# Extra PE warm-up matmuls in the attention prologue: two new placements of keep_warm, with their target banks and waits

A Trainium2 kernel in raw Bass, reviewed for correctness before it was run.

## The reference

~~~python
import numpy as np
import jax
import jax.numpy as jnp
def _softmax(x, axis=-1):
    return jax.nn.softmax(x, axis=axis)
def _gelu(x):
    return jax.nn.gelu(x, approximate=True)
def _silu(x):
    return jax.nn.silu(x)
def _sigmoid(x):
    return jax.nn.sigmoid(x)
def _layernorm(x, axis=-1, eps=1e-05):
    m = jnp.mean(x, axis=axis, keepdims=True)
    v = jnp.var(x, axis=axis, keepdims=True)
    return (x - m) / jnp.sqrt(v + eps)
def _scatter_add(tgt, idx, src, axis=0):
    return tgt.at[idx].add(src)
def _segment_sum(src, seg, n):
    return jax.ops.segment_sum(src, seg, n)
kernel_name = 'mk_xattn_ffn_d1_seqx_r4_129f37'
def setup_inputs(seed: int=0):
    np.random.seed(seed)
    _w = jnp.asarray
    def _rec_inputs():
        import jax
        import jax.numpy as jnp
        _rk = jax.random.key(seed)
        x = 7.22e-05 + 1 * jax.random.normal(jax.random.fold_in(_rk, 1), (4, 512, 512), jnp.float32)
        _lenS = 512 - jax.random.randint(jax.random.fold_in(_rk, 7), (4,), 0, max(1, 512 // 4) + 1, jnp.int32)
        _lenS2 = 512 - jax.random.randint(jax.random.fold_in(_rk, 8), (4,), 0, max(1, 512 // 4) + 1, jnp.int32)
        _ctx_1024P = jax.random.normal(jax.random.fold_in(_rk, 11), (4, 16, 256), jnp.float32)
        _ctx_1024c = jax.random.dirichlet(jax.random.fold_in(_rk, 511), 0.3 * jnp.ones((16,), jnp.float32), (4, 512))
        _ctx_1024t = jnp.einsum('bsk,bkd->bsd', _ctx_1024c, _ctx_1024P)
        _ctx_1024t = _ctx_1024t * jax.lax.rsqrt(jnp.mean(jnp.square(_ctx_1024t)) + 1e-12) * 0.953939
        ctx_1024 = 2.81802e-05 + 1.00001 * (_ctx_1024t + 0.3 * jax.random.normal(jax.random.fold_in(_rk, 611), (4, 512, 256), jnp.float32))
        return (x, ctx_1024)
    x, ctx_1024 = _rec_inputs()
    def _L0_xattn_setup():
        import jax, jax.numpy as jnp
        import numpy as np
        key = jax.random.key(seed)
        ks = jax.random.split(key, 6)
        B, L, N, C, D = (8, 128, 512, 256, 128)
        return {'teacher_logits': jax.random.normal(ks[0], (B, L, N), dtype=jnp.float32), 'teacher_features': jax.random.normal(ks[1], (B, N, C), dtype=jnp.float32), 'Wq': jax.random.normal(ks[2], (D, C), dtype=jnp.float32) * (1.0 / np.sqrt(C)), 'bq': jnp.zeros((D,), dtype=jnp.float32), 'Wk': jax.random.normal(ks[3], (D, C), dtype=jnp.float32) * (1.0 / np.sqrt(C)), 'bk': jnp.zeros((D,), dtype=jnp.float32)}
    _L0_xattn_all = _L0_xattn_setup()
    _L0_xattn_in = {k: v for k, v in _L0_xattn_all.items() if k in ('Wq', 'bq', 'Wk', 'bk')}
    del _L0_xattn_all
    def _L0_ffn_setup():
        import jax, jax.numpy as jnp
        import numpy as np
        HIDDEN = 512
        INTER = 2048
        COMPRESSION = 128.9
        def _n_ctrl(out_size, in_size):
            return max(16, int(out_size * in_size / COMPRESSION))
        def _catmull_rom_grid(n_ctrl, n_samples):
            t = np.linspace(0.0, n_ctrl - 1.0, n_samples, dtype=np.float64)
            i = np.clip(np.floor(t).astype(np.int64), 0, n_ctrl - 2)
            f = (t - i).astype(np.float32)
            idx = np.stack([np.clip(i + k, 0, n_ctrl - 1) for k in (-1, 0, 1, 2)], axis=0)
            return (jnp.asarray(idx.astype(np.int32)), jnp.asarray(f))
        def spline_reconstruct(control_points, out_size, in_size):
            n = out_size * in_size
            idx, f = _catmull_rom_grid(control_points.shape[0], n)
            p0, p1, p2, p3 = (control_points[idx[0]], control_points[idx[1]], control_points[idx[2]], control_points[idx[3]])
            f2 = f * f
            f3 = f2 * f
            w = 0.5 * (2.0 * p1 + (p2 - p0) * f + (2.0 * p0 - 5.0 * p1 + 4.0 * p2 - p3) * f2 + (3.0 * p1 - p0 - 3.0 * p2 + p3) * f3)
            return w.reshape(out_size, in_size)
        key = jax.random.key(seed)
        k0, k1, k2, k3 = jax.random.split(key, 4)
        hidden_states = jax.random.normal(k0, (4, 512, HIDDEN), dtype=jnp.float32)
        gate_cp = jax.random.normal(k1, (_n_ctrl(INTER, HIDDEN),), dtype=jnp.float32) * 0.02
        up_cp = jax.random.normal(k2, (_n_ctrl(INTER, HIDDEN),), dtype=jnp.float32) * 0.02
        down_cp = jax.random.normal(k3, (_n_ctrl(HIDDEN, INTER),), dtype=jnp.float32) * 0.02
        return {'hidden_states': hidden_states, 'gate_cp': gate_cp, 'up_cp': up_cp, 'down_cp': down_cp}
    _L0_ffn_all = _L0_ffn_setup()
    _L0_ffn_in = {k: v for k, v in _L0_ffn_all.items() if k in ('gate_cp', 'up_cp', 'down_cp')}
    del _L0_ffn_all
    return {'x': x, 'ctx_1024': ctx_1024, 'L0_xattn_Wq': _L0_xattn_in['Wq'], 'L0_xattn_bq': _L0_xattn_in['bq'], 'L0_xattn_Wk': _L0_xattn_in['Wk'], 'L0_xattn_bk': _L0_xattn_in['bk'], 'L0_ffn_gate_cp': _L0_ffn_in['gate_cp'], 'L0_ffn_up_cp': _L0_ffn_in['up_cp'], 'L0_ffn_down_cp': _L0_ffn_in['down_cp']}
def reference(x, ctx_1024, L0_xattn_Wq, L0_xattn_bq, L0_xattn_Wk, L0_xattn_bk, L0_ffn_gate_cp, L0_ffn_up_cp, L0_ffn_down_cp):
    import jax
    import jax.numpy as jnp
    def _L0_xattn_ref(teacher_logits, teacher_features, Wq, bq, Wk, bk):
        import jax, jax.numpy as jnp
        import numpy as np
        query = jnp.einsum('bnc,dc->bnd', teacher_features, Wq) + bq
        key = jnp.einsum('bnc,dc->bnd', teacher_features, Wk) + bk
        energy = jnp.einsum('bnd,bmd->bnm', query, key)
        attention = jax.nn.softmax(energy, axis=-1)
        x_m = jnp.einsum('bln,bmn->blm', teacher_logits, attention)
        return x_m
    def _L0_ffn_ref(hidden_states, gate_cp, up_cp, down_cp):
        import jax, jax.numpy as jnp
        import numpy as np
        HIDDEN = 512
        INTER = 2048
        COMPRESSION = 128.9
        def _n_ctrl(out_size, in_size):
            return max(16, int(out_size * in_size / COMPRESSION))
        def _catmull_rom_grid(n_ctrl, n_samples):
            t = np.linspace(0.0, n_ctrl - 1.0, n_samples, dtype=np.float64)
            i = np.clip(np.floor(t).astype(np.int64), 0, n_ctrl - 2)
            f = (t - i).astype(np.float32)
            idx = np.stack([np.clip(i + k, 0, n_ctrl - 1) for k in (-1, 0, 1, 2)], axis=0)
            return (jnp.asarray(idx.astype(np.int32)), jnp.asarray(f))
        def spline_reconstruct(control_points, out_size, in_size):
            n = out_size * in_size
            idx, f = _catmull_rom_grid(control_points.shape[0], n)
            p0, p1, p2, p3 = (control_points[idx[0]], control_points[idx[1]], control_points[idx[2]], control_points[idx[3]])
            f2 = f * f
            f3 = f2 * f
            w = 0.5 * (2.0 * p1 + (p2 - p0) * f + (2.0 * p0 - 5.0 * p1 + 4.0 * p2 - p3) * f2 + (3.0 * p1 - p0 - 3.0 * p2 + p3) * f3)
            return w.reshape(out_size, in_size)
        gate_w = spline_reconstruct(gate_cp, INTER, HIDDEN)
        up_w = spline_reconstruct(up_cp, INTER, HIDDEN)
        down_w = spline_reconstruct(down_cp, HIDDEN, INTER)
        gate = jnp.einsum('bsh,ih->bsi', hidden_states, gate_w)
        up = jnp.einsum('bsh,ih->bsi', hidden_states, up_w)
        inter = jax.nn.silu(gate) * up
        return jnp.einsum('bsi,hi->bsh', inter, down_w)
    x = x + _L0_xattn_ref(_layernorm(x, axis=-1), ctx_1024, L0_xattn_Wq, L0_xattn_bq, L0_xattn_Wk, L0_xattn_bk)
    x = x + _L0_ffn_ref(_layernorm(x, axis=-1), L0_ffn_gate_cp, L0_ffn_up_cp, L0_ffn_down_cp)
    return x
_drawn_inputs = setup_inputs
def setup_inputs(seed=0):
    import zlib
    import numpy as np
    out = dict(_drawn_inputs(seed))
    spreads = {'L0_xattn_bq': (0.0, 0.1), 'L0_xattn_bk': (0.0, 0.1)}
    factors = {}
    for name, (base, spread) in spreads.items():
        noise = np.random.default_rng([zlib.crc32(name.encode()), seed]).standard_normal(out[name].shape)
        drawn = base * np.exp(spread * noise) if base else spread * noise
        out[name] = jnp.asarray(drawn.astype(out[name].dtype))
    for name, factor in factors.items():
        out[name] = (out[name] * factor).astype(out[name].dtype)
    return out
~~~

## The kernel before

This version passed the check below.

Parts that the change does not touch are left out, as marked.

~~~python
import numpy as np
import concourse.bass as bass
from concourse import mybir
from contextlib import ExitStack
BF16 = mybir.dt.np(mybir.dt.bfloat16)
B, TOK, HID, CTX, DK, INTER = 4, 512, 512, 256, 128, 2048
NCTRL = int(INTER * HID / 128.9)
STEP = (NCTRL - 1) / (INTER * HID - 1)
PERIOD = 1 / STEP
P = 128
NT = HID // P
CLS = 4
MT = INTER // P
G_NODES = 4 * CLS + 1
G_FN = 2 * G_NODES
G_K = 3 * G_FN
TAPS = 8
POWERS = 4
WROWS = TAPS * POWERS
D_EDGES = (0, 32, 64, 94, 130, 164, 196, 227, 262, 292, 327, 355, 387, 421, 453, 485, 521, 552, 582, 617, 650, 685,
           714, 744, 781, 814, 845, 878, 911, 942, 978, 1008, 1040, 1073, 1108, 1136, 1171, 1205, 1237, 1268, 1300,
           1331, 1364, 1398, 1431, 1465, 1492, 1527, 1564, 1593, 1625, 1660, 1694, 1722, 1757, 1791, 1824, 1854, 1883,
           1919, 1953, 1986, 2018, 2048)
D_CELLS = len(D_EDGES) - 1
D_NODES = len(D_EDGES)
D_LIVE = 64
BLK = P // CLS
SHIFT = 7
STRIP = CLS * 2 * BLK
PAIRS = MT // 2
RES = 2 * CLS + PAIRS
LAG = 3
HALF = 64
WIDTH = PERIOD / 4
S2, S3 = 256.0, 2048.0
EPS = 1e-5
# ... lines 37 to 45 left out
TAP_VALUE = 0.5 * np.array([[0, -1, 2, -1], [2, 0, -5, 3], [0, 1, 4, -3], [0, 0, -1, 1]])
TAP_SLOPE = 0.5 * np.array([[-1, 4, -3, 0], [0, -10, 9, 0], [1, 8, -9, 0], [0, -2, 3, 0]]) * WIDTH * STEP
# ... lines 48 to 53 left out
def cell_residual(pos, left, right, knot):
    inside = (knot > left) & (knot < right)
    knot = np.where(inside, knot, right)
    width = right - left
    _, _, value, slope = hermite((pos - left) / width)
    x, e = np.maximum(pos - knot, 0) * STEP, (right - knot) * STEP
    r2 = x**2 - (value * e**2 + slope * 2 * e * width * STEP)
    r3 = x**3 - (value * e**3 + slope * 3 * e**2 * width * STEP)
    return np.where(inside, r2, 0) * S2, np.where(inside, r3, 0) * S3
def gate_layout():
    start = np.arange(INTER) * HID * STEP
# ... lines 65 to 86 left out
def constants():
# ... lines 88 to 91 left out
    c["g_basis"] = np.tile(u.transpose(1, 0, 2)[:, :, None], (1, 1, 3, 1)).reshape(P, CLS * G_K).astype(np.float32)
# ... lines 93 to 95 left out
    at["g_win"] = at["g_node"] = np.tile(control(knot[byclass] + np.arange(-2, TAPS - 2)[:, None]), (POWERS, 1))
    power = np.zeros((POWERS, TAPS, INTER))
    coef = np.zeros((2, 2, WROWS, CLS, G_K))
    jump = {2: np.array([0.5, -1, 0, 1, -0.5]), 3: np.array([0.5, -2, 3, -2, 0.5])}
    pick = np.zeros((2, 2, 2, 32, CLS, 2, P))
    r2, r3 = np.zeros((P, INTER)), np.zeros((P, INTER))
    for a in range(CLS):
        h = hidden[a * P:(a + 1) * P]
        for n in range(4):
            for gu in range(2):
                pick[gu, :, gu, n:n + 5, a, 0, cell[h] // CLS == n] = jump[2] / S2
                pick[gu, :, gu, n:n + 5, a, 1, cell[h] // CLS == n] = jump[3] / S3
        i = rows[a].ravel()
        place = ((knot[i] + (cell[h] // CLS)[:, None]) - start[i]) * PERIOD
# ... lines 110 to 126 left out
    c["g_power"] = np.tile(power.reshape(WROWS, INTER), (2, 1)).astype(np.float32)
    c["g_coef"] = coef.reshape(2, 2 * WROWS, CLS * G_K).transpose(1, 0, 2).astype(np.float32)
    c["g_pick"] = pick.transpose(1, 2, 3, 0, 4, 5, 6).reshape(P, 2, CLS * 2 * P).astype(BF16)
    c["g_winlow"] = np.where(np.arange(P) >= HALF, -1.0, 0.0).reshape(P, 1).astype(np.float32)
    c["g_r2"], c["g_r3"] = r2.astype(np.float16), r3.astype(np.float16)
    edges = np.array(D_EDGES) - 0.5
# ... lines 133 to 136 left out
    c["d_coef"] = taps.transpose(0, 2, 3, 1).reshape(P, 4 * HID).astype(np.float32)
    basis, spread = np.zeros((P, MT, D_LIVE)), np.zeros((HALF, MT, P))
    left, right = edges[:-1], edges[1:]
    row0 = hidden * (INTER * STEP)
# ... lines 141 to 145 left out
    for m in range(MT):
# ... lines 147 to 150 left out
        if not np.isclose(basis[:, m].sum(), full.sum()):
            raise ValueError("a tile's cells outside its class")
        spread[k, m, np.arange(P)] = 0.5 / S2
        both = np.stack(cell_residual(tiles[m][:, None], left[k][:, None], right[k][:, None], place[k]))
        both = both.reshape(2, P, CLS, CLS, BLK)
# ... lines 156 to 160 left out
    c["d_spread"] = np.tile(spread.reshape(HALF, INTER), (2, 1)).astype(BF16)
# ... lines 162 to 164 left out
def xattn_spline_ffn_kernel(nc: bass.Bass, d, out: bass.AP):
    f32, f32r, bf16, fp16 = mybir.dt.float32, mybir.dt.float32r, mybir.dt.bfloat16, mybir.dt.float16
    ALU, ACT, AX = mybir.AluOpType, mybir.ActivationFunctionType, mybir.AxisListType
    ctx = ExitStack()
    with ctx:
        def sb(name, shape, dt, stack=ctx):
            return stack.enter_context(nc.sbuf_tensor(name, shape, dt))
        def sem(name):
            return ctx.enter_context(nc.semaphore(name))
# ... lines 174 to 205 left out
        power = sb("power", [2 * WROWS, INTER], f32, prep)
        pick = sb("pick", [P, 2, CLS, 2, P], bf16, prep)
        sb("pad", [P, MT * STRIP - INTER - CLS * 2 * P], f32, prep)
        coef = sb("coef", [2 * WROWS, 2, CLS, G_K], f32, prep)
# ... lines 210 to 213 left out
        knots = sb("knots", [P, 5, HID], f32, prep)
        spread = sb("spread", [P, MT, P], bf16, prep)
        basis_f = sb("basis_f", [P, MT, D_LIVE], f32, prep)
        d_coef = sb("d_coef", [P, 4, HID], f32, prep)
        d_pt = sb("d_pt", [P, 4, HID], f32, prep)
        prep.close()
        again = ExitStack()
        sb("pad2", [P, MT * STRIP + 2 * CLS * G_K + 4 * HID + INTER], f32, again)
        rd3 = sb("rd3", [P, MT * STRIP], fp16, again)
        rd2 = sb("rd2", [P, MT * STRIP], fp16, again)
        again.close()
        d_r = sb("d_r", [P, MT, STRIP], f32r)
        ih = sb("ih", [P, MT, TOK], f32r)
        xres = sb("xres", [P, NT, HID], f32)
        inter = sb("inter", [P, 3, TOK], f32)
        il = sb("il", [P, 2, TOK], f32r)
        zd = sb("zd", [P, 2, TOK], f32r)
        zg = sb("zg", [G_K, TOK], f32r)
        ja, jb = (win[:, n * HID:(n + 1) * HID] for n in range(2))
        jump = [knots[:, 3 + n, 0:HID // 2].bitcast(bf16) for n in range(2)]
        def in_blocks(row, w):
            return row.rearrange("p (g r l) -> p g r l", g=CLS, r=CLS)[:, :, blocks(w)]
        def live(part, w):
            first, n = 2 * w, 16 if w + 1 < CLS else 15
            row = d_u[:, CLS * w:CLS * (w + 1), part]
            if w + 1 < CLS:
                return row.rearrange("p m (q e) -> p m q e", e=8)[:, :, :, first:first + 4]
            return row[:, :, first:first + 8 * n].rearrange("p m (q e) -> p m q e", e=8)[:, :, :, 0:4]
        def live_basis(w):
            n = 16 if w + 1 < CLS else 15
            return basis_f[:, CLS * w:CLS * (w + 1), 0:4 * n].rearrange("p m (q e) -> p m q e", e=4)
        def in_tiles(psum):
            return psum[0:G_K, :].rearrange("p (w n) -> p w n", w=CLS)
        bank = [ctx.enter_context(nc.psum_tensor(f"bank{n}", [P, 512], f32)) for n in range(8)]
        gbank, ubank, obank = bank[0:2], bank[2:4], bank[0:4]
        zgbank, zdbank = bank[4], bank[5]
        abank = bank[6:8]
        names = """wqk_in bqk_in ident_in basis_in ctx_in x_in xt_in win_in pick_in power_in coef_in r_in rd_in dnode_in dbasis_in
            knot_in out_stored
            consts_set du_zero win_hi win_split power_done node_mm node_hi node_done
            jump_sums jump_k2 jump_c jump_d jump_hi jump_split res_mm res_mul res_done
            dtap_mul dtap_sum dv_hi dv_done du_hi du_done
            qk_mm qk_done energy_mm max_done exp_done rinv_done prob_done pT_mm ph_done pl_done
            stats1 mv1_done ve1_done rstd1_done nmr_done xh_done xsplit_done xm_mm xm_scaled x1_added
            stats2 mv2_done ve2_done rstd2_done xn2_done xn2T_mm xn2t_copied xn2r_done
            x1_kept zg_mm zg_hi zg_done g_mm u_mm silu_done mult_done ih_done il_done zd_mm zd_hi zd_done
            out_mm out_added"""
        s = {n: sem(n) for n in names.split()}
        def attention_only(st):
            st.constants()
            st.split_windows(0)
            st.powers(0)
            for t in range(1, 3):
                st.split_windows(t)
            st.qk(0)
            st.split_windows(3)
            st.energy(0, 0)
            st.powers(1)
            for t in range(2):
                st.softmax(0, t)
            st.spread(0)
            for t in range(2, 4):
                st.powers(t)
            st.residual(0)
            st.energy(0, 1)
            st.spread(1)
            st.keep_warm(0, 8)
            st.spread(2)
            st.residual(1)
            st.energy(0, 2)
            st.residual(2)
            st.spread(3)
            st.keep_warm(0, 5)
            st.residual(3)
            st.spread(4)
            for t in range(2, 4):
                st.softmax(0, t)
            st.energy(0, 3)
            st.jump_inputs()
            st.spread(5)
            st.keep_warm(0, 5)
            for r in range(4, 6):
                st.residual(r)
            st.node_weights(0)
            st.stats(0)
            st.node_weights(1)
            st.keep_warm(1, 3)
            st.residual(6)
            st.node_weights(2)
            st.keep_warm(1, 4)
            st.spread(6)
            st.node_weights(3)
            st.keep_warm(1, 14)
            st.scale(0)
            st.jumps()
            st.residual(7)
            st.prob_t(0, 0)
            st.split_x(0)
            st.node_weights(4)
            for r in range(7, 9):
                st.spread(r)
            for t in range(2):
                st.split_prob(0, t)
            st.spread(9)
            st.node_weights(5)
            for t in range(2, 4):
                st.split_prob(0, t)
            st.prob_t(0, 1)
            st.node_weights(6)
            for t in range(2, 4):
                st.prob_t(0, t)
            st.node_weights(7)
            st.mean_shift(0)
            st.down_nodes()
            st.residual(8)
            for t in range(2):
                st.xm(0, t)
            st.spread(10)
            st.add_xm(0, 0)
            st.xm(0, 2)
            st.residual(9)
            st.add_xm(0, 1)
            st.residual(10)
            st.add_xm(0, 2)
            st.residual(11)
            st.spread(11)
            st.add_xm(0, 3)
            st.xm(0, 3)
            st.spread(12)
            st.residual(12)
            st.spread(13)
            st.residual(13)
            st.cast_t(0, 0)
            for t in range(2):
                st.norm_t(0, t)
            st.residual(14)
            st.spread(14)
            st.cast_t(0, 1)
            st.norm_t(0, 2)
            st.residual(15)
            st.cast_t(0, 2)
            st.norm_t(0, 3)
            st.cast_t(0, 3)
            st.spread(15)
            st.down_factors()
        def ffn(st, b, a=None):
            st.project(b)
            for m in range(2):
                st.activate(b, m)
            st.round_inter(b, 0)
            st.activate(b, 2)
            st.round_inter(b, 1)
            st.activate(b, 3)
            st.round_inter(b, 2)
            if a is not None:
                st.qk(a)
            st.gate_up(b, 0)
            st.activate(b, 4)
            st.gate_up(b, 1)
            st.round_inter(b, 3)
            st.gate_up(b, 2)
            st.activate(b, 5)
            st.gate_up(b, 3)
            for m in range(4, 6):
                st.round_inter(b, m)
            st.down_basis(b, 0)
            st.activate(b, 6)
            for m in range(4, 6):
                st.gate_up(b, m)
            st.down_basis(b, 1)
            st.activate(b, 7)
            st.down_basis(b, 2)
            st.gate_up(b, 6)
            st.round_inter(b, 6)
            st.down_basis(b, 3)
            st.round_inter(b, 7)
            st.gate_up(b, 7)
            for m in range(8, 10):
                st.activate(b, m)
            st.down_basis(b, 4)
            st.gate_up(b, 8)
            if a is not None:
                for t in range(2):
                    st.softmax(a, t)
            st.round_inter(b, 8)
            st.gate_up(b, 9)
            if a is not None:
                st.energy(a, 0)
            st.round_inter(b, 9)
            if a is not None:
                st.softmax(a, 2)
                st.energy(a, 1)
                st.softmax(a, 3)
                st.scale(a)
            for m in range(5, 7):
                st.down_basis(b, m)
            st.activate(b, 10)
            if a is not None:
                st.energy(a, 2)
            st.activate(b, 11)
            if a is not None:
                st.split_prob(a, 0)
                st.energy(a, 3)
            st.down_basis(b, 7)
            st.gate_up(b, 10)
            st.down_basis(b, 8)
            st.gate_up(b, 11)
            st.down_basis(b, 9)
            st.round_inter(b, 10)
            if a is not None:
                st.prob_t(a, 0)
            st.gate_up(b, 12)
            if a is not None:
                st.prob_t(a, 1)
            st.gate_up(b, 13)
            st.activate(b, 12)
            if a is not None:
                st.prob_t(a, 2)
            st.down_basis(b, 10)
            st.gate_up(b, 14)
            if a is not None:
                st.prob_t(a, 3)
            st.gate_up(b, 15)
            if a is not None:
                st.split_prob(a, 1)
            st.down_basis(b, 11)
            st.round_inter(b, 11)
# ... lines 441 to 499 left out
        def _(sp):
# ... lines 501 to 517 left out
            load(power[:], "g_power", "power_in")
            load(pick[:].rearrange("p u a k n -> p u (a k n)"), "g_pick", "pick_in")
            load(r2g[:], "g_r2", "r_in")
            load(r3g[:], "g_r3", "r_in")
            load(spread[:].rearrange("p m n -> p (m n)"), "d_spread", "knot_in")
            load(knots[:].rearrange("p w n -> p (w n)"), "d_knot", "knot_in")
            load(basis_f[:].rearrange("p m n -> p (m n)"), "d_basis", "dbasis_in")
# ... lines 525 to 551 left out
            with sp.Fori(0, B - 2) as b:
                batch(b, True)
            batch(B - 2, False)
            for t in range(NT):
# ... lines 556 to 558 left out
        def _(act):
            class Stages:
                def constants():
                    pass
                def keep_warm(where, n):
                    pass
                def split_windows(a):
# ... lines 566 to 568 left out
                def qk(b):
                    for n in range(2):
                        act.wait_ge(s["qk_mm"], 2 * b + n + 1)
                        if n == 0:
                            act.wait_ge(s["bqk_in"], 2 * 16)
                            if not (isinstance(b, int) and b == 0):
                                act.wait_ge(s["x1_added"], NT * b)
                        nc.scalar.activation(qk_[:, n], abank[n][:], ACT.Identity, bias=bqk[:, n:n + 1]).then_inc(s["qk_done"], 1)
                def stats(b):
                    pass
                def energy(b, t):
                    pass
                def softmax(b, t):
                    act.wait_ge(s["max_done"], NT * b + t + 1)
                    if t == 0 and not (isinstance(b, int) and b == 0):
                        act.wait_ge(s["zg_mm"], b)
                    nc.scalar.activation(prob[:, t], abank[t % 2][:], ACT.Exp, bias=nmax[:, t:t + 1],
                                         accum_out=rsum[:, t:t + 1]).then_inc(s["exp_done"], 1)
                def mean_shift(b):
                    pass
                def scale(b):
                    pass
                def spread(r):
                    pass
                def residual(r):
# ... lines 594 to 596 left out
                def split_prob(b, t):
                    act.wait_ge(s["pT_mm"], NT * b + t + 1)
                    nc.scalar.activation(ph[:, t], abank[t % 2][:], ACT.Copy).then_inc(s["ph_done"], 1)
                def split_x(b):
                    act.wait_ge(s["xt_in"], 16 * (b + 1))
# ... lines 602 to 606 left out
                def node_weights(u):
                    n, a = u // CLS, u % CLS
                    act.wait_ge(s["node_mm"], u + 1)
                    nc.scalar.activation(gu_v[n][:, a:MT:CLS], in_tiles(bank[4 + u % 2]), ACT.Copy).then_inc(s["node_hi"], 1)
                def down_nodes():
                    act.wait_ge(s["dtap_sum"], 2)
# ... lines 613 to 627 left out
                def add_xm(b, t):
# ... lines 629 to 631 left out
                    if t >= 2:
                        act.wait_ge(s["x1_added"], NT * b + t - 1)
                    nc.scalar.activation(xm_[:, t % 2], abank[t % 2][:], ACT.Identity, bias=nmr1[:, t:t + 1],
                                         scale=rstd1[:, t:t + 1]).then_inc(s["xm_scaled"], 1)
                def cast_t(b, t):
                    act.wait_ge(s["xn2T_mm"], NT * b + t + 1)
                    nc.scalar.activation(xn2T[:, t], abank[t % 2][:], ACT.Copy).then_inc(s["xn2t_copied"], 1)
                def norm_t(b, t):
                    pass
# ... lines 641 to 669 left out
        def _(dve):
            V = nc.vector
            class Stages:
                def constants():
                    V.memset(eps[:], EPS)
                    V.memset(ones[:], 1.0).then_inc(s["out_stored"], 1)
                    V.memset(neghalf[:], -0.5).then_inc(s["consts_set"], 1)
                def keep_warm(where, n):
                    pass
                def split_windows(a):
# ... lines 680 to 699 left out
                def softmax(b, t):
                    dve.wait_ge(s["energy_mm"], NT * b + t + 1)
                    V.tensor_reduce(nmax[:, t:t + 1], abank[t % 2][:], AX.X, ALU.max, negate=True).then_inc(s["max_done"], 1)
                def scale(b):
                    dve.wait_ge(s["exp_done"], NT * (b + 1))
                    V.reciprocal(rinv[:], rsum[:]).then_inc(s["rinv_done"], 1)
                    dve.wait_ge(s["rinv_done"], b + 1)
                    for t in range(NT):
                        V.tensor_scalar(prob[:, t], prob[:, t], rinv[:, t:t + 1], None, ALU.mult).then_inc(s["prob_done"], 1)
                def spread(r):
                    pass
                def residual(r):
# ... lines 712 to 719 left out
                    for k, part in enumerate((r2g, r3g) if r < 2 * CLS else (rd2, rd3)):
                        V.tensor_tensor(prod2[:, r % 2, k], bank[2 * (r % 2) + k][:], part[:, n * HID:(n + 1) * HID], ALU.mult).then_inc(s["res_mul"], 1)
                def prob_t(b, t):
                    pass
                def split_prob(b, t):
                    dve.wait_ge(s["ph_done"], NT * b + t + 1)
                    V.tensor_tensor(pl[:, t], abank[t % 2][:], ph[:, t].bitcast(f32), ALU.subtract).then_inc(s["pl_done"], 1)
                def split_x(b):
                    dve.wait_ge(s["xh_done"], b + 1)
# ... lines 729 to 731 left out
                def node_weights(u):
# ... lines 733 to 736 left out
                    part = gu_v[n][:, a:MT:CLS]
                    V.scalar_tensor_tensor(part, part.bitcast(f32), g_low[:, 1:2], in_tiles(bank[4 + u % 2]), ALU.mult, ALU.add).then_inc(s["node_done"], 1)
                def down_nodes():
                    dve.wait_ge(s["dtap_mul"], 4)
# ... lines 741 to 810 left out
        def _(pool):
            G = nc.gpsimd
            class Stages:
                def constants():
                    G.memset(d_u[:].bitcast(f32), 0.0).then_inc(s["du_zero"], 1)
                def keep_warm(where, n):
                    pass
                def split_windows(a):
# ... lines 819 to 825 left out
                    pool.wait_ge(s["ve1_done"], b + 1)
                    G.tensor_tensor(rstd1[:], ve1[:], neghalf[:], ALU.pow).then_inc(s["rstd1_done"], 1)
                def energy(b, t):
                    pass
                def softmax(b, t):
                    pass
                def mean_shift(b):
                    pass
                def scale(b):
                    pass
                def spread(r):
                    pass
                def residual(r):
                    pool.wait_ge(s["res_mul"], 2 * r + 2)
                    if r < 2 * CLS:
                        dst = gu_r[r // CLS][:, r % CLS]
                    else:
                        if r == 2 * CLS:
                            pool.wait_ge(s["node_mm"], 2 * CLS)
                        dst = d_r[:, 2 * (r - 2 * CLS):2 * (r - 2 * CLS) + 2].rearrange("p m n -> p (m n)")
                    G.tensor_tensor(dst, prod2[:, r % 2, 0], prod2[:, r % 2, 1], ALU.add).then_inc(s["res_done"], 1)
                def prob_t(b, t):
                    pass
                def split_prob(b, t):
                    pass
                def split_x(b):
                    pass
                def powers(a):
                    if a == 0:
                        pool.wait_ge(s["win_in"], 5 * 16)
                        pool.wait_ge(s["power_in"], 16)
                    c = slice(a * HID, (a + 1) * HID)
                    G.tensor_tensor(power[:, c], power[:, c], win[0:2 * WROWS, c], ALU.mult).then_inc(s["power_done"], 1)
                def node_weights(u):
                    pass
                def down_nodes():
                    pool.wait_ge(s["dnode_in"], 32)
                    for k in range(4):
                        G.tensor_tensor(d_coef[:, k], d_coef[:, k], d_pt[:, k], ALU.mult).then_inc(s["dtap_mul"], 1)
                def jump_inputs():
                    pool.wait_ge(s["knot_in"], 32)
                    pool.wait_ge(s["win_split"], CLS)
                    pool.wait_ge(s["power_done"], CLS)
                    G.tensor_tensor(ja, knots[:, 0], knots[:, 4], ALU.subtract).then_inc(s["jump_sums"], 1)
                    G.tensor_tensor(jb, knots[:, 3], knots[:, 1], ALU.subtract).then_inc(s["jump_sums"], 1)
                    pool.wait_ge(s["jump_sums"], 2)
                    G.tensor_tensor(knots[:, 0], knots[:, 0], knots[:, 4], ALU.add).then_inc(s["jump_sums"], 1)
                    G.tensor_tensor(knots[:, 1], knots[:, 1], knots[:, 3], ALU.add).then_inc(s["jump_sums"], 1)
                def jumps():
                    pass
                def down_factors():
                    pass
                def xm(b, t):
                    pass
                def add_xm(b, t):
                    pool.wait_ge(s["mv2_done"], NT * b + t + 1)
                    G.tensor_tensor(ve2[:, t:t + 1], mv2[:, t, 1:2], eps[:, t:t + 1], ALU.add).then_inc(s["ve2_done"], 1)
                    pool.wait_ge(s["ve2_done"], NT * b + t + 1)
                    G.tensor_tensor(rstd2[:, t:t + 1], ve2[:, t:t + 1], neghalf[:, t:t + 1], ALU.pow).then_inc(s["rstd2_done"], 1)
                def cast_t(b, t):
                    pass
                def norm_t(b, t):
                    pass
                def project(b):
                    pool.wait_ge(s["res_done"], RES)
                    pool.wait_ge(s["du_done"], CLS)
                    pool.wait_ge(s["dv_done"], 1)
                    pool.wait_ge(s["x1_added"], NT * (b + 1))
                    pool.wait_ge(s["out_stored"], 16 * NT * b + 1)
                    G.tensor_tensor(xres[:], x[:], ones[:].broadcast_to([P, NT, HID]), ALU.mult).then_inc(s["x1_kept"], 1)
                def gate_up(b, m):
                    pass
                def activate(b, m):
                    pass
                def round_inter(b, m):
                    pool.wait_ge(s["ih_done"], MT * b + m + 1)
                    if m >= 2:
                        pool.wait_ge(s["zd_mm"], MT * b + m - 1)
                    G.tensor_tensor(il[:, m % 2], inter[:, m % 3], ih[:, m].bitcast(f32), ALU.subtract).then_inc(s["il_done"], 1)
                def down_basis(b, m):
                    pass
                def down_split(b):
                    pass
                def down(b, t, tiles):
                    pass
                def down_tail(b, t):
                    pass
            program(pool, Stages)
        @block.tensor
        def _(pe):
            mm = nc.tensor.matmul
            class Stages:
                def constants():
                    pe.wait_ge(s["wqk_in"], 2 * 16)
                def keep_warm(where, n):
                    if where:
                        pe.wait_ge(s["exp_done"], 3)
                    for _ in range(n):
                        mm((bank[4], abank[0])[where][:], pick[:, 0, 0, 0], pick[:, 0, 0:2].rearrange("p a k c -> p (a k c)"), start=True, stop=True)
                def split_windows(a):
                    pass
                def qk(b):
                    pe.wait_ge(s["ctx_in"], 16 * (b + 1))
                    pe.wait_ge(s["xn2t_copied"], NT * b)
                    for n in range(2):
                        for c in range(CTX // P):
                            last = mm(abank[n][:], wqk[:, n, c], ctxT[:, c], start=c == 0, stop=c == CTX // P - 1)
                        last.then_inc(s["qk_mm"], 1)
                def stats(b):
                    pass
                def energy(b, t):
                    if t == 0:
                        pe.wait_ge(s["qk_done"], 2 * b + 2)
                    if t >= 2:
                        pe.wait_ge(s["exp_done"], NT * b + t - 1)
                    mm(abank[t % 2][:], qk_[:, 0, t * P:(t + 1) * P], qk_[:, 1], start=True, stop=True).then_inc(s["energy_mm"], 1)
                def softmax(b, t):
                    pass
                def mean_shift(b):
                    pass
                def scale(b):
                    pass
                def residual(r):
                    pass
                def spread(r):
                    if r >= 2:
                        pe.wait_ge(s["res_mul"], 2 * (r - 1))
                    if r < CLS:
                        pe.wait_ge(s["win_split"], r + 1)
                    if r == 0:
                        pe.wait_ge(s["pick_in"], 16)
                    if r == 2 * CLS:
                        pe.wait_ge(s["jump_split"], 2)
                    for k in range(2):
                        dst = bank[2 * (r % 2) + k]
                        if r < 2 * CLS:
                            c = slice(r % CLS * HID, (r % CLS + 1) * HID)
                            last = mm(dst[:], pick[:, r // CLS, r % CLS, k], win_hl[:, c], start=True, stop=True)
                        else:
                            for n in range(2):
                                m = 2 * (r - 2 * CLS) + n
                                last = mm(dst[:, n * STRIP:(n + 1) * STRIP], spread_[:, m], in_blocks(jump[k], m // CLS), start=True, stop=True)
                    last.then_inc(s["res_mm"], 1)
                def prob_t(b, t):
                    if t == 0:
                        pe.wait_ge(s["ident_in"], 16)
                        pe.wait_ge(s["prob_done"], NT * (b + 1))
                    if t >= 2:
                        pe.wait_ge(s["pl_done"], NT * b + t - 1)
                    for m in range(NT):
                        last = nc.tensor.transpose(abank[t % 2][:, m * P:(m + 1) * P], prob[:, m, t * P:(t + 1) * P], ident[:])
                    last.then_inc(s["pT_mm"], 1)
                def split_prob(b, t):
                    pass
                def split_x(b):
                    pass
                def powers(a):
                    pass
                def node_weights(u):
                    n, a = u // CLS, u % CLS
                    if u == 0:
                        pe.wait_ge(s["coef_in"], 2 * 16)
                    pe.wait_ge(s["power_done"], a + 1)
                    if u >= 2:
                        pe.wait_ge(s["node_done"], u - 1)
                    mm(bank[4 + u % 2][0:G_K], coef[:, n, a], power[:, a * HID:(a + 1) * HID], start=True, stop=True).then_inc(s["node_mm"], 1)
                def down_nodes():
                    pass
                def jump_inputs():
                    pass
                def jumps():
                    pass
                def down_factors():
                    pass
                def xm(b, t):
                    if t == 0:
                        pe.wait_ge(s["xsplit_done"], b + 1)
                        pe.wait_ge(s["pl_done"], NT * (b + 1))
                    if t >= 2:
                        pe.wait_ge(s["xm_scaled"], NT * b + t - 1)
                    c = slice(t * P, (t + 1) * P)
                    for n in range(NT):
                        mm(abank[t % 2][:], xh[:, n, c], ph[:, n], start=n == 0, stop=False)
                        mm(abank[t % 2][:], xh[:, n, c], pl[:, n], start=False, stop=False)
                        last = mm(abank[t % 2][:], xl[:, n, c], ph[:, n], start=False, stop=n == NT - 1)
                    last.then_inc(s["xm_mm"], 1)
                def add_xm(b, t):
                    pass
                def norm_t(b, t):
                    if t == 0:
                        pe.wait_ge(s["xn2_done"], NT * (b + 1))
                        pe.wait_ge(s["xm_scaled"], NT * (b + 1))
                    if t >= 2:
                        pe.wait_ge(s["xn2t_copied"], NT * b + t - 1)
                    for l in range(NT):
                        last = nc.tensor.transpose(abank[t % 2][:, l * P:(l + 1) * P], xn2[:, l, t * P:(t + 1) * P], ident[:])
                    last.then_inc(s["xn2T_mm"], 1)
                def cast_t(b, t):
                    pass
                def project(b):
                    pe.wait_ge(s["xn2t_copied"], NT * (b + 1))
                    pe.wait_ge(s["node_done"], 2 * CLS)
                    pe.wait_ge(s["basis_in"], 16)
                    for a in range(CLS):
                        last = mm(zgbank[0:G_K, :], g_basis[:, a], xn2T[:, a], start=a == 0, stop=a == CLS - 1)
                    last.then_inc(s["zg_mm"], 1)
                def gate_up(b, m):
# ... lines 1033 to 1039 left out
                    for n, (dst, read) in enumerate(((gbank, "silu_done"), (ubank, "mult_done"))):
                        if m >= 2:
                            pe.wait_ge(s[read], MT * b + m - 1)
                        mm(dst[m % 2][:], gu_r[n][:, a, w * P:(w + 1) * P], xn2r[:, a], start=True, stop=False)
                    for n, (dst, done) in enumerate(((gbank, "g_mm"), (ubank, "u_mm"))):
                        mm(dst[m % 2][:], gu_v[n][:, m], zg[:], start=False, stop=True).then_inc(s[done], 1)
                def activate(b, m):
                    pass
                def round_inter(b, m):
                    pass
                def down_basis(b, m):
                    if m == 0:
                        pe.wait_ge(s["zd_done"], b)
                    pe.wait_ge(s["ih_done"], MT * b + m + 1)
                    mm(zdbank[:], d_u[:, m, 0], ih[:, m], start=m == 0, stop=False)
                    mm(zdbank[:], d_u[:, m, 1], ih[:, m], start=False, stop=False)
                    pe.wait_ge(s["il_done"], MT * b + m + 1)
                    mm(zdbank[:], d_u[:, m, 0], il[:, m % 2], start=False, stop=m == MT - 1).then_inc(s["zd_mm"], 1)
                def down_split(b):
                    pass
                def down(b, t, tiles):
# ... lines 1061 to 1066 left out
                    for m in tiles:
                        mm(in_blocks(obank[t][:], m // CLS), ih[:, m, t * P:(t + 1) * P], d_r[:, m], start=m == 0, stop=False, skip_group_check=True)
                def down_tail(b, t):
                    if t == 0:
                        pe.wait_ge(s["zd_done"], b + 1)
                    for z, v in ((0, 0), (0, 1), (1, 0)):
                        last = mm(obank[t][:], zd[:, z, t * P:(t + 1) * P], d_v[:, v], start=False, stop=(z, v) == (1, 0), skip_group_check=True)
                    last.then_inc(s["out_mm"], 1)
            qk_, spread_ = qk, spread
            program(pe, Stages)
def kernel(x, ctx_1024, L0_xattn_Wq, L0_xattn_bq, L0_xattn_Wk, L0_xattn_bk, L0_ffn_gate_cp, L0_ffn_up_cp, L0_ffn_down_cp):
# ... lines 1078 to 1093 left out
    d = {k[3:]: nc.dram_tensor(k, v.shape, mybir.dt.from_np(v.dtype), kind="ExternalInput").ap() for k, v in arrays.items()}
    out = nc.dram_tensor("out", (B, NT, P, HID), mybir.dt.float32, kind="ExternalOutput").ap()
# ... lines 1096 to 1100 left out
~~~

## The change

The prologue leaves the tensor engine idle while the vector and pool engines work through the residual stages, so its clock falls back to half rate. The change fills more of those gaps with throwaway matmuls: on `abank[1]` around `spread(7)` and `spread(8)`, and on `bank[4]` after `spread(12)` and `spread(13)`. `keep_warm` gains two target codes. Each has a wait that lets the bank's last reader finish before the dummy product overwrites it. The results are never read, since the next real user of each bank begins with `start=True` or a transpose.

~~~diff
--- before.py
+++ after.py
@@ -309,10 +309,12 @@
             st.residual(7)
             st.prob_t(0, 0)
             st.split_x(0)
             st.node_weights(4)
-            for r in range(7, 9):
-                st.spread(r)
+            st.spread(7)
+            st.keep_warm(2, 5)
+            st.spread(8)
+            st.keep_warm(2, 2)
             for t in range(2):
                 st.split_prob(0, t)
             st.spread(9)
             st.node_weights(5)
@@ -339,10 +341,12 @@
             st.spread(11)
             st.add_xm(0, 3)
             st.xm(0, 3)
             st.spread(12)
+            st.keep_warm(3, 6)
             st.residual(12)
             st.spread(13)
+            st.keep_warm(3, 11)
             st.residual(13)
             st.cast_t(0, 0)
             for t in range(2):
                 st.norm_t(0, t)
@@ -917,12 +921,14 @@
             class Stages:
                 def constants():
                     pe.wait_ge(s["wqk_in"], 2 * 16)
                 def keep_warm(where, n):
-                    if where:
-                        pe.wait_ge(s["exp_done"], 3)
+                    if where in (1, 2):
+                        pe.wait_ge(s["exp_done"], 2 + where)
+                    if where == 3:
+                        pe.wait_ge(s["node_done"], 2 * CLS - 1)
                     for _ in range(n):
-                        mm((bank[4], abank[0])[where][:], pick[:, 0, 0, 0], pick[:, 0, 0:2].rearrange("p a k c -> p (a k c)"), start=True, stop=True)
+                        mm((bank[4], abank[0], abank[1], bank[4])[where][:], pick[:, 0, 0, 0], pick[:, 0, 0:2].rearrange("p a k c -> p (a k c)"), start=True, stop=True)
                 def split_windows(a):
                     pass
                 def qk(b):
                     pe.wait_ge(s["ctx_in"], 16 * (b + 1))
~~~

## The check

The check is the build for the chip, then a run in the instruction-level simulator with its race detector on. The run must end, and the outputs must be finite and agree with the reference within bounds. The ways it can end:

A. it passes
B. a data race: two accesses to the same memory (SBUF, PSUM or DRAM) that nothing orders, a PSUM bank conflict among them
C. a semaphore race: a wait that different increments can meet, or an increment or clear that is not ordered with a wait and can change what the wait sees
D. deadlock or hang: instructions wait on each other for ever, whether the build finds the cycle, the simulator stops, or the run times out
E. NaN or inf turns up in an output or on the way
F. wrong values: finite, but they differ from the reference by more than the check allows
G. a read of memory that was never written or still holds another tile's data, or an access out of bounds
H. the build refuses the kernel: no space, an operand or instruction that the hardware rules do not allow, or a check of the builder such as low-precision accumulation
I. the chip stops the program with an error

## The review, before the run

**Source operand of the dummy matmuls (least trusted).** Every `keep_warm` reads `pick[:, 0, 0, 0]` and `pick[:, 0, 0:2]`. `pick` belongs to `prep`, and its space is handed out again after `prep.close()`.

In 4-byte words per partition, `power` takes 0..2047. `pick` has 2·4·2·128 = 2048 bf16 elements, so it takes 2048..3071. `pad` has 4096 − 2048 − 1024 = 1024 words and takes 3072..4095. `d_r` is `MT * STRIP` = 16·256 = 4096 words and is the first tensor allocated after the overlay, so it covers exactly these three. The lines that open `prep` are not shown, but `pad`'s formula and Pool's `node_mm` wait before the first `d_r` write both agree with this layout.

Pool's `residual(r)` for r ≥ 8 writes `d_r[:, 2 * (r - 2 * CLS):2 * (r - 2 * CLS) + 2]`, which is 512 words:
- r = 8..11 cover `power`, words 0..2047.
- r = 12 covers 2048..2559, which is exactly `pick[:, 0]`.
- r = 13 covers the other half of `pick`.

The dummy matmuls read words 2048..2303, all inside what `residual(12)` writes.

**What orders them.** Pool's `residual(12)` waits for `res_mul` ≥ 26, the two DVE products of r = 12. Those need `spread(12)`, whose last matmul raises `res_mm`. Pool's only other guard in `residual` is `node_mm` ≥ 8, taken at r = 8. Both signals come from PE instructions issued before `keep_warm(3, 6)`, so neither says anything about those six reads.

For `keep_warm(3, 11)`, `spread(13)` waits for `res_mul` ≥ 24, the products of r = 11. PE never waits on `res_done` here. The new wait, `node_done` ≥ 7, concerns only `bank[4]`. Pool's write of `d_r[:, 8:10]` is therefore unordered against both groups of reads.

The timing is also close. Six warm 512-column matmuls take about 1.3 µs and the eleven about 2.4 µs. Two 512-element DVE products from PSUM take about 1.3 µs before Pool starts, so its write can fall in the middle of the dummy reads.

In the old version the last reads of `pick` were the earlier warm-ups and `spread(7)`. All of them precede `node_weights(7)` on PE, so `node_mm` ≥ 8 covered them. The new placement breaks that.

**Code 2, `abank[1]`.** Its previous reader is the exponential of `softmax(0, 3)`. The wait is `exp_done` ≥ 4, and the max of that tile precedes the exponential through `max_done`. The next writer is `prob_t(0, 1)`, on PE and later in order. `split_prob(0, 0)` reads `abank[0]`, a different bank. These reads of `pick` precede `node_weights(7)` and stay covered. Safe.

**Code 3, `bank[4]` as a destination.** Even `u` use `bank[4]`. The last is u = 6, and `node_done` ≥ 7 includes its DVE read. The ACT read precedes that DVE step. u = 7 is in `bank[5]`. The next user is `project`, with `start=a == 0`. Safe.

**Code 1.** `2 + where` = 3, as before. Code 0 still has no wait. Safe.

**Deadlock.** `exp_done` ≥ 4 is already implied by `prob_t(0, 0)`, which needs all four `prob_done`. `node_done` ≥ 7 is implied before `spread(12)` by `res_mul` ≥ 22, because DVE runs all its `node_weights` before `residual(8)`. No cycle.

**Semaphores.** No increments are added, and both awaited counters only rise, each raised by one engine. Safe.

**Shapes and banks.** The operands are 128×128 and 128×512 and fill one bank, as before.

**Numerics.** The dummy result is discarded, so outputs would probably be right. Late dummy reads could take `d_r` bits as bf16 and make a NaN in `bank[4]`, but the unordered access is the more basic fault. The race detector should report it whatever the values.

Chances: A 8%, B 84%, C 1%, D 1%, E 2%, F 1%, G 2%, H 1%, I 0%.

Forecast: B.

## The result

The version failed with a data race.

~~~text
RaceCondition: Single-core race (core 0)
WRITE(d_r) without proper synchronization with prior op READ(pick) which is PE instruction #183, but this WRITE is only synchronized with PE instructions through #162.
Prior Instruction I-1506 :  PE Matmult out=[dt.float32@bank4_set:[[512, 128], [1, 512]]] in=[dt.bfloat16@pick_set:[[2048, 128], [1, 512]], dt.bfloat16@pick_set:[[2048, 128], [1, 128]]] start_tensor_calc=True stop_tensor_calc=True tile_size=(128, 128) tile_position=(0, 0) 
Current Instruction I-1077 :  PL TensorTensor wait:S[res_mul]>=26 out=[dt.float32r@d_r_set+2048:[[4096, 128], [1, 512]]] in=[dt.float32@prod2_set:[[2048, 128], [1, 512]], dt.float32@prod2_set+512:[[2048, 128], [1, 512]]] op=AluOpType.add  update:S[res_done]++1
~~~

## The repair

A later version passed the same check. Against the failing version:

~~~diff
--- before.py
+++ after.py
@@ -921,19 +921,22 @@
             class Stages:
                 def constants():
                     pe.wait_ge(s["wqk_in"], 2 * 16)
                 def keep_warm(where, n):
                     if where in (1, 2):
                         pe.wait_ge(s["exp_done"], 2 + where)
                     if where == 3:
                         pe.wait_ge(s["node_done"], 2 * CLS - 1)
                     for _ in range(n):
-                        mm((bank[4], abank[0], abank[1], bank[4])[where][:], pick[:, 0, 0, 0], pick[:, 0, 0:2].rearrange("p a k c -> p (a k c)"), start=True, stop=True)
+                        if where == 3:
+                            mm(bank[4][:], spread_[:, 0], spread_[:, 0:4].rearrange("p m n -> p (m n)"), start=True, stop=True)
+                        else:
+                            mm((bank[4], abank[0], abank[1])[where][:], pick[:, 0, 0, 0], pick[:, 0, 0:2].rearrange("p a k c -> p (a k c)"), start=True, stop=True)
                 def split_windows(a):
                     pass
                 def qk(b):
                     pe.wait_ge(s["ctx_in"], 16 * (b + 1))
                     pe.wait_ge(s["xn2t_copied"], NT * b)
                     for n in range(2):
                         for c in range(CTX // P):
                             last = mm(abank[n][:], wqk[:, n, c], ctxT[:, c], start=c == 0, stop=c == CTX // P - 1)
                         last.then_inc(s["qk_mm"], 1)
~~~

## Why

**The fault.** `keep_warm` takes its operands from `pick`, whatever its target bank. The change places two calls late: `st.keep_warm(3, 6)` after `st.spread(12)` and `st.keep_warm(3, 11)` after `st.spread(13)`. By then the space of `pick` is being given to `d_r`.

**The overlay.** In 4-byte words per partition, `power` has 2048, `pick` 1024 (2048 bf16 elements) and `pad` 1024. Together that is the 4096 words of `d_r`, `MT * STRIP`. Pool's `residual(r)` with r ≥ 8 adds two products into two tiles of `d_r`, 512 words each time. For r = 12 the destination is `d_r[:, 8:10]`, from word 2048.

The message shows this instruction. Its output is `d_r_set+2048` with 512 elements, its wait is `S[res_mul]>=26`, which is 2·12 + 2, and its inputs are `prod2` at 0 and 512. The dummy matmul reads the first 512 and first 128 bf16 elements of `pick`, words 2048 to 2303. All of them lie in the written range.

**The missing order.** Two of Pool's waits on PE's progress bear on this write:
- `pool.wait_ge(s["node_mm"], 2 * CLS)` at r = 8 covers PE up to `node_weights(7)`.
- `res_mul` ≥ 26 covers PE up to the last matmul of `spread(12)`, through DVE's products.

The dummies come after both points. The new wait on `node_done` makes PE wait for the readers of `bank[4]`. It tells Pool nothing.

**The numbers.** The write is ordered through PE #162 and the read is #183, which is 21 later. After `spread(12)` PE runs 6 dummies, the 4 matmuls of `spread(13)` and 11 dummies, and 6 + 4 + 11 = 21. If each matmul takes one number and waits take none, #162 is the last matmul of `spread(12)` and #183 is the last of the eleven dummies. By the same count the six earlier dummies, #163 to #168, are equally unordered with this write, though the message names only one read.

Before the change, the last reads of `pick` were `spread(7)` and the earlier warm-ups. All precede `node_weights(7)` on PE, so `node_mm` ≥ 8 released the buffer correctly.

**The repair.** For `where == 3` the operands become `spread_[:, 0]` and `spread_[:, 0:4]`, also 128×128 and 128×512 bf16, so the PE work is of the same shape. `pick` then has no reader after `node_weights(7)`, and the `node_mm` wait is again enough. This cures the race, because the late read of `pick` is gone.

The new source is already loaded: `spread(8)` and `spread(9)` read those same tiles earlier in PE order. In the passing run the race detector reported no later write to their space as unordered with the dummies. The layout lines for `spread` are incomplete, so the exact later owner is not settled here.

The `else` branch only restates the old operands for codes 0, 1 and 2 and plays no part. The `node_done` wait, the `exp_done` waits and the placements of code 2 stay as they were, and the repaired version passes with them. So neither the new destination banks nor the code 2 calls were at fault.

A PE increment attached to the last dummy matmul itself, awaited by Pool before `residual(12)`, should also order the two. It would hold Pool back; not run.

## On a chip

The unordered access would exist on a chip too, and the dummies could multiply bytes of `pick` already replaced in part by `d_r`, but damage to the outputs is unlikely. The product goes to `bank[4]`, whose next visible user, `project`, begins with `start=a == 0`, and the Trainium skill's page "PSUM — Partial Sum Buffer" says that a first matmul overwrites old data. The rest of this judgement is read from the code; no chip run supports it.

## The review in hindsight

The review was right in letter and in place. The deciding step was to treat the dummies' source as a buffer with a lifetime, although their result is thrown away. It laid `power`, `pick` and `pad` against `d_r`, found that `residual(12)` writes words 2048 to 2559, and saw the dummy reads at 2048 to 2303 inside them.

It then listed what Pool waits for and placed each signal in PE order: "Both signals come from PE instructions issued before `keep_warm(3, 6)`". The tool says the same with "only synchronized with PE instructions through #162".

It also kept the destination banks apart from the source operand and closed them one by one, which the repair bears out: it leaves the banks and waits alone and changes only the operands for code 3.

The paragraph on timing was not needed. The tool's message speaks of missing synchronization and says nothing of overlap in time.

## What to carry to other kernels

When reads are added or moved later, find out whether the source's memory is handed to another tensor, and check that the new owner's wait covers the new last reader. A wait written for the old last reader does not move with the code. Throwaway work needs the same check as real work: a discarded result does not make its operand reads safe, and a wait that protects the destination bank does not by itself protect the source.
